# Column convolution recast as 64×64 array tiles with per-batch half swaps, together with a reordered channel pipeline and load schedule

A Trainium2 kernel in Tile, reviewed for correctness before it was run.

## The reference

~~~python
import numpy as np
import jax
import jax.numpy as jnp
def _softmax(x, axis=-1):
    return jax.nn.softmax(x, axis=axis)
def _gelu(x):
    return jax.nn.gelu(x, approximate=True)
def _silu(x):
    return jax.nn.silu(x)
def _sigmoid(x):
    return jax.nn.sigmoid(x)
def _layernorm(x, axis=-1, eps=1e-5):
    m = jnp.mean(x, axis=axis, keepdims=True)
    v = jnp.var(x, axis=axis, keepdims=True)
    return (x - m) / jnp.sqrt(v + eps)
def _scatter_add(tgt, idx, src, axis=0):
    return tgt.at[idx].add(src)
def _segment_sum(src, seg, n):
    return jax.ops.segment_sum(src, seg, n)
kernel_name = 'mk_conv_seq_d2_conv_nhwc256_4ca787'
def setup_inputs(seed: int = 0):
    np.random.seed(seed)
    _w = jnp.asarray
    def _rec_inputs():
        import jax
        import jax.numpy as jnp
        _gk = jax.random.key(seed)
        x = -0.0003929 + 0.9999 * jax.random.normal(jax.random.fold_in(_gk, 1), (4, 64, 256, 256), jnp.float32)
        return x
    x = _rec_inputs()
    def _L0_conv_setup():
        import jax, jax.numpy as jnp
        import numpy as np
        import math
        B, D_MODEL, EMB, ORDER, SEQ = (4, 64, 33, 64, 256)
        TARGET, FAST_PCT, SLOW_PCT = (0.01, 0.3, 1.5)
        def _pos_emb(L, emb_dim):
            t = jnp.linspace(0.0, 1.0, L)[None, :, None]
            bands = (emb_dim - 1) // 2
            t_r = jnp.linspace(0.0, L - 1.0, L)[None, :, None]
            w = 2.0 * math.pi * t_r / L
            f = jnp.linspace(0.0001, bands - 1.0, bands)[None, None]
            zc = jnp.exp(-1j * f * w)
            z = jnp.concatenate([t, zc.real, zc.imag], axis=-1)
            return (z.astype(jnp.float32), t.astype(jnp.float32))
        def _implicit_filter(z, w1, b1, w2, b2, w3, b3, wo, freq, t, deltas):
            h = jnp.sin(freq * (z @ w1 + b1))
            h = jnp.sin(freq * (h @ w2 + b2))
            h = jnp.sin(freq * (h @ w3 + b3))
            h = h @ wo
            decay = jnp.exp(-t * jnp.abs(deltas))
            return h * decay
        key = jax.random.key(seed)
        ks = jax.random.split(key, 24)
        z, _ = _pos_emb(SEQ, EMB)
        def lin(k, fan_in, fan_out):
            return jax.random.normal(k, (fan_in, fan_out), jnp.float32) / np.sqrt(fan_in)
        inp = {'x': jax.random.normal(ks[0], (B, D_MODEL, SEQ, SEQ), jnp.float32), 'z': z, 'Xw1': lin(ks[1], EMB, ORDER), 'Xb1': jax.random.normal(ks[2], (ORDER,), jnp.float32) * 0.02, 'Xw2': lin(ks[3], ORDER, ORDER), 'Xb2': jax.random.normal(ks[4], (ORDER,), jnp.float32) * 0.02, 'Xw3': lin(ks[5], ORDER, ORDER), 'Xb3': jax.random.normal(ks[6], (ORDER,), jnp.float32) * 0.02, 'Xwo': lin(ks[7], ORDER, D_MODEL), 'Xfreq': jnp.ones((1, ORDER), jnp.float32), 'Yw1': lin(ks[8], EMB, ORDER), 'Yb1': jax.random.normal(ks[9], (ORDER,), jnp.float32) * 0.02, 'Yw2': lin(ks[10], ORDER, ORDER), 'Yb2': jax.random.normal(ks[11], (ORDER,), jnp.float32) * 0.02, 'Yw3': lin(ks[12], ORDER, ORDER), 'Yb3': jax.random.normal(ks[13], (ORDER,), jnp.float32) * 0.02, 'Ywo': lin(ks[14], ORDER, D_MODEL), 'Yfreq': jnp.ones((1, ORDER), jnp.float32), 'bias': jax.random.normal(ks[15], (D_MODEL,), jnp.float32), 'L': SEQ}
        return inp
    _L0_conv_all = _L0_conv_setup()
    _L0_conv_in = {k: v for k, v in _L0_conv_all.items() if k in ('z', 'Xw1', 'Xb1', 'Xw2', 'Xb2', 'Xw3', 'Xb3', 'Xwo', 'Xfreq', 'Yw1', 'Yb1', 'Yw2', 'Yb2', 'Yw3', 'Yb3', 'Ywo', 'Yfreq', 'bias', )}
    del _L0_conv_all
    def _L1_conv_setup():
        import jax, jax.numpy as jnp
        import numpy as np
        BN_EPS = 1e-05
        key = jax.random.key(seed)
        k1, k2 = jax.random.split(key)
        B, P, S, D = (8, 64, 256, 256)
        x = jax.random.normal(k1, (B, P, S, D), dtype=jnp.float32)
        std = np.sqrt(2.0 / (S * S)).astype(np.float32)
        weights = jax.random.normal(k2, (P, S, S), dtype=jnp.float32) * std
        gamma = jnp.ones((P,), dtype=jnp.float32)
        beta = jnp.zeros((P,), dtype=jnp.float32)
        return {'x': x, 'weights': weights, 'gamma': gamma, 'beta': beta}
    _L1_conv_all = _L1_conv_setup()
    _L1_conv_in = {k: v for k, v in _L1_conv_all.items() if k in ('weights', 'gamma', 'beta', )}
    del _L1_conv_all
    return {
        "x": x,
        "L0_conv_z": _L0_conv_in["z"],
        "L0_conv_Xw1": _L0_conv_in["Xw1"],
        "L0_conv_Xb1": _L0_conv_in["Xb1"],
        "L0_conv_Xw2": _L0_conv_in["Xw2"],
        "L0_conv_Xb2": _L0_conv_in["Xb2"],
        "L0_conv_Xw3": _L0_conv_in["Xw3"],
        "L0_conv_Xb3": _L0_conv_in["Xb3"],
        "L0_conv_Xwo": _L0_conv_in["Xwo"],
        "L0_conv_Xfreq": _L0_conv_in["Xfreq"],
        "L0_conv_Yw1": _L0_conv_in["Yw1"],
        "L0_conv_Yb1": _L0_conv_in["Yb1"],
        "L0_conv_Yw2": _L0_conv_in["Yw2"],
        "L0_conv_Yb2": _L0_conv_in["Yb2"],
        "L0_conv_Yw3": _L0_conv_in["Yw3"],
        "L0_conv_Yb3": _L0_conv_in["Yb3"],
        "L0_conv_Ywo": _L0_conv_in["Ywo"],
        "L0_conv_Yfreq": _L0_conv_in["Yfreq"],
        "L0_conv_bias": _L0_conv_in["bias"],
        "L1_conv_weights": _L1_conv_in["weights"],
        "L1_conv_gamma": _L1_conv_in["gamma"],
        "L1_conv_beta": _L1_conv_in["beta"],
    }
def reference(x, L0_conv_z, L0_conv_Xw1, L0_conv_Xb1, L0_conv_Xw2, L0_conv_Xb2, L0_conv_Xw3, L0_conv_Xb3, L0_conv_Xwo, L0_conv_Xfreq, L0_conv_Yw1, L0_conv_Yb1, L0_conv_Yw2, L0_conv_Yb2, L0_conv_Yw3, L0_conv_Yb3, L0_conv_Ywo, L0_conv_Yfreq, L0_conv_bias, L1_conv_weights, L1_conv_gamma, L1_conv_beta):
    import jax
    import jax.numpy as jnp
    def _L0_conv_ref(x, z, Xw1, Xb1, Xw2, Xb2, Xw3, Xb3, Xwo, Xfreq, Yw1, Yb1, Yw2, Yb2, Yw3, Yb3, Ywo, Yfreq, bias, L):
        import jax, jax.numpy as jnp
        import numpy as np
        import math
        B, D_MODEL, EMB, ORDER, SEQ = (4, 64, 33, 64, 256)
        TARGET, FAST_PCT, SLOW_PCT = (0.01, 0.3, 1.5)
        def _pos_emb(L, emb_dim):
            t = jnp.linspace(0.0, 1.0, L)[None, :, None]
            bands = (emb_dim - 1) // 2
            t_r = jnp.linspace(0.0, L - 1.0, L)[None, :, None]
            w = 2.0 * math.pi * t_r / L
            f = jnp.linspace(0.0001, bands - 1.0, bands)[None, None]
            zc = jnp.exp(-1j * f * w)
            z = jnp.concatenate([t, zc.real, zc.imag], axis=-1)
            return (z.astype(jnp.float32), t.astype(jnp.float32))
        def _implicit_filter(z, w1, b1, w2, b2, w3, b3, wo, freq, t, deltas):
            h = jnp.sin(freq * (z @ w1 + b1))
            h = jnp.sin(freq * (h @ w2 + b2))
            h = jnp.sin(freq * (h @ w3 + b3))
            h = h @ wo
            decay = jnp.exp(-t * jnp.abs(deltas))
            return h * decay
        d_model = x.shape[1]
        t = jnp.linspace(0.0, 1.0, L)[None, :, None].astype(jnp.float32)
        max_dec = math.log(TARGET) / FAST_PCT
        min_dec = math.log(TARGET) / SLOW_PCT
        deltas = jnp.linspace(min_dec, max_dec, d_model)[None, None].astype(jnp.float32)
        hx = _implicit_filter(z, Xw1, Xb1, Xw2, Xb2, Xw3, Xb3, Xwo, Xfreq, t, deltas)
        hy = _implicit_filter(z, Yw1, Yb1, Yw2, Yb2, Yw3, Yb3, Ywo, Yfreq, t, deltas)
        k = jnp.einsum('ijk,imk->ijmk', hx, hy)[0]
        k = jnp.transpose(k, (2, 0, 1))
        fft_size = 2 * L
        k_f = jnp.fft.rfft2(k, s=(fft_size, fft_size)) / fft_size
        u_f = jnp.fft.rfft2(x.astype(jnp.float32), s=(fft_size, fft_size))
        y = jnp.fft.irfft2(u_f * k_f, s=(fft_size, fft_size))[..., :L, :L]
        out = y + x * bias[:, None, None]
        return out.astype(x.dtype)
    def _L1_conv_ref(x, weights, gamma, beta):
        import jax, jax.numpy as jnp
        import numpy as np
        BN_EPS = 1e-05
        D = x.shape[-1]
        inv_dim = 1.0 / jnp.sqrt(jnp.asarray(D, dtype=x.dtype))
        scores = jnp.einsum('bpsd,bptd->bpst', x, x) * inv_dim
        red = jnp.sum(scores * weights[None], axis=-1, keepdims=True)
        y = x + red
        mean = jnp.mean(y, axis=(0, 2, 3), keepdims=True)
        var = jnp.var(y, axis=(0, 2, 3), keepdims=True)
        y_hat = (y - mean) * jax.lax.rsqrt(var + BN_EPS)
        return y_hat * gamma[None, :, None, None] + beta[None, :, None, None]
    def _gn(v, G=32, eps=1e-5):
        B_, H_, W_, C_ = v.shape
        g = v.reshape(B_, H_, W_, G, C_ // G)
        m = jnp.mean(g, axis=(1, 2, 4), keepdims=True)
        s = jnp.var(g, axis=(1, 2, 4), keepdims=True)
        return ((g - m) / jnp.sqrt(s + eps)).reshape(v.shape)
    def _ln_c(v, eps=1e-6):
        m = jnp.mean(v, axis=-1, keepdims=True)
        s = jnp.var(v, axis=-1, keepdims=True)
        return (v - m) / jnp.sqrt(s + eps)
    def _ln_t(v, eps=1e-5):
        m = jnp.mean(v, axis=-1, keepdims=True)
        s = jnp.var(v, axis=-1, keepdims=True)
        return (v - m) / jnp.sqrt(s + eps)
    def _to_tokens(v):
        B_, H_, W_, C_ = v.shape
        return v.reshape(B_, H_ * W_, C_)
    def _from_tokens(t, like):
        return t.reshape(like.shape)
    x = _L0_conv_ref(x, L0_conv_z, L0_conv_Xw1, L0_conv_Xb1, L0_conv_Xw2, L0_conv_Xb2, L0_conv_Xw3, L0_conv_Xb3, L0_conv_Xwo, L0_conv_Xfreq, L0_conv_Yw1, L0_conv_Yb1, L0_conv_Yw2, L0_conv_Yb2, L0_conv_Yw3, L0_conv_Yb3, L0_conv_Ywo, L0_conv_Yfreq, L0_conv_bias, 256)
    x = _L1_conv_ref(x, L1_conv_weights, L1_conv_gamma, L1_conv_beta)
    return x
_drawn_inputs = setup_inputs
def setup_inputs(seed=0):
    import zlib
    import numpy as np
    out = dict(_drawn_inputs(seed))
    spreads = {'L0_conv_Xfreq': (1.0, 0.6),
     'L0_conv_Yfreq': (1.0, 0.6),
     'L1_conv_gamma': (1.0, 0.2),
     'L1_conv_beta': (0.0, 0.1)}
    factors = {'L0_conv_Xb1': 8.0,
     'L0_conv_Xb2': 8.0,
     'L0_conv_Xb3': 8.0,
     'L0_conv_Yb1': 8.0,
     'L0_conv_Yb2': 8.0,
     'L0_conv_Yb3': 8.0}
    for name, (base, spread) in spreads.items():
        noise = np.random.default_rng([zlib.crc32(name.encode()), seed]).standard_normal(out[name].shape)
        drawn = base * np.exp(spread * noise) if base else spread * noise
        out[name] = jnp.asarray(drawn.astype(out[name].dtype))
    for name, factor in factors.items():
        out[name] = (out[name] * factor).astype(out[name].dtype)
    return out
~~~

## The kernel before

This version passed the check below.

~~~python
import math
from contextlib import ExitStack
import concourse.bass as bass
import concourse.tile as tile
from concourse import bass_isa, mybir
from concourse._compat import with_exitstack
F32 = mybir.dt.float32
AF = mybir.ActivationFunctionType
ALU = mybir.AluOpType
RED = bass_isa.ReduceOp
PSUM = bass.MemoryType.PSUM
DRAM = bass.MemoryType.DRAM
B, C, S = 4, 64, 256
P = 128
EMB = 33
FFT = 2 * S
GW = S + P
BN_EPS = 1e-5
PI2_A = 6.28125
PI2_B = 0.0019340515136718750
PI2_C = 2.0 * math.pi - PI2_A - PI2_B
ROUND = 1.5 * 2.0**23
PI_IN = 3.1415925
@with_exitstack
def conv_scores_bn_kernel(
    ctx: ExitStack,
    tc: tile.TileContext,
    x: bass.AP,
    xT: bass.AP,
    wl: bass.AP,
    zT: bass.AP,
    fw: bass.AP,
    fb: bass.AP,
    decay: bass.AP,
    chan: bass.AP,
    eye: bass.AP,
    out: bass.AP,
):
    nc = tc.nc
    const = ctx.enter_context(tc.tile_pool(name="const", bufs=1))
    dram = ctx.enter_context(tc.tile_pool(name="dram", bufs=1, space=DRAM))
    ld = ctx.enter_context(tc.tile_pool(name="ld", bufs=3))
    wk = ctx.enter_context(tc.tile_pool(name="wk", bufs=2))
    sm = ctx.enter_context(tc.tile_pool(name="sm", bufs=3))
    xs, xts, ws, hs = {}, {}, {}, {}
    def load_x(c):
        xin = ld.tile([P, 2, B, S], F32, tag="xin", name=f"xin_{c}")
        nc.sync.dma_start(xin, x[c])
        xt = ld.tile([P, 2, B, S], F32, tag="xt", name=f"xt_{c}")
        nc.sync.dma_start(xt, xT[c])
        w = ld.tile([P, 4, P], F32, tag="w", name=f"w_{c}")
        nc.sync.dma_start(w, wl[c])
        xs[c], xts[c], ws[c] = xin, xt, w
    zT_sb = const.tile([EMB, S], F32, name="zT_sb")
    nc.sync.dma_start(zT_sb, zT)
    fw_sb = const.tile([P, 4, P], F32, name="fw_sb")
    nc.scalar.dma_start(fw_sb, fw)
    fb_sb = const.tile([P, 4], F32, name="fb_sb")
    nc.sync.dma_start(fb_sb, fb)
    decay_sb = const.tile([P, S], F32, name="decay_sb")
    nc.scalar.dma_start(decay_sb, decay)
    chan_sb = const.tile([P, 3, C], F32, name="chan_sb")
    nc.scalar.dma_start(chan_sb.rearrange("p a c -> p (a c)"), chan.to_broadcast([P, 3 * C]))
    eye_sb = const.tile([P, P], F32, name="eye_sb")
    nc.scalar.dma_start(eye_sb, eye)
    eps = const.tile([P, 1], F32, name="eps")
    nc.vector.memset(eps, BN_EPS)
    gam = const.tile([P, C], F32, name="gam")
    nc.vector.tensor_scalar(gam, chan_sb[:, 1, :], -0.5, None, ALU.mult)
    g_sb = const.tile([P, GW], F32, name="g_sb")
    nc.vector.memset(g_sb[:, :P], 0.0)
    load_x(0)
    g_dram = dram.tile([P, GW], F32, name="g_dram")
    with tc.tile_pool(name="fps", bufs=2, space=PSUM) as fps:
        rhs = zT_sb
        for layer in range(3):
            K = rhs.shape[0]
            ph = fps.tile([P, S], F32, tag="ph", name=f"ph_{layer}")
            nc.tensor.matmul(ph, lhsT=fw_sb[:K, layer, :], rhs=rhs, start=True, stop=True)
            a = wk.tile([P, S], F32, tag="fa", name=f"fa_{layer}")
            nc.vector.tensor_scalar(
                a, ph, fb_sb[:, layer : layer + 1], fb_sb[:, 3:4], ALU.add, ALU.mult
            )
            k = wk.tile([P, S], F32, tag="fk", name=f"fk_{layer}")
            nc.vector.tensor_scalar(k, a, 1.0 / (2.0 * math.pi), ROUND, ALU.mult, ALU.add)
            nc.vector.tensor_scalar(k, k, ROUND, None, ALU.subtract)
            for part in (PI2_A, PI2_B, PI2_C):
                nc.vector.scalar_tensor_tensor(a, k, -part, a, ALU.mult, ALU.add)
            nc.vector.tensor_scalar(a, a, PI_IN, -PI_IN, ALU.min, ALU.max)
            h = wk.tile([P, S], F32, tag="fh", name=f"fh_{layer}")
            nc.scalar.activation(h, a, AF.Sin)
            rhs = h
        ph = fps.tile([P, S], F32, tag="ph", name="ph_out")
        nc.tensor.matmul(ph, lhsT=fw_sb[:, 3, :], rhs=rhs, start=True, stop=True)
        nc.vector.tensor_tensor(g_sb[:, P:], ph, decay_sb, ALU.mult)
        nc.sync.dma_start(g_dram, g_sb)
    def load_h(c):
        toep = ld.tile([P, 2, S], F32, tag="toep", name=f"toep_{c}")
        src = bass.AP(
            g_dram.tensor, g_dram.offset + c * GW + 1, [[1, P], [C * GW, 2], [1, S]]
        )
        nc.sync.dma_start(toep, src)
        hs[c] = toep
    ps1 = ctx.enter_context(tc.tile_pool(name="ps1", bufs=2, space=PSUM))
    ps2 = ctx.enter_context(tc.tile_pool(name="ps2", bufs=3, space=PSUM))
    psg = ctx.enter_context(tc.tile_pool(name="psg", bufs=3, space=PSUM))
    st8 = {}
    def conv_rows(c, z, bs):
        xin, toep = xs[c], hs[c]
        for b in bs:
            p1 = ps1.tile([P, 2, S], F32, tag="p1", name=f"p1_{c}_{b}")
            for m in range(2):
                cols = bass.ts(m, P)
                nc.tensor.matmul(
                    p1[:, m, :], lhsT=xin[:, 0, b, cols], rhs=toep[:, 0, :],
                    start=True, stop=False,
                )
                nc.tensor.matmul(
                    p1[:, m, P:], lhsT=xin[:, 1, b, cols], rhs=toep[:, 0, :P],
                    start=False, stop=True,
                )
            nc.scalar.copy(z[:, :, b, :], p1)
    def conv_cols(c, z, h, mo, last=False):
        xt, toep, x0 = xts[c], hs[c], st8[c][0]
        bs = slice(2 * h, 2 * h + 2)
        p2 = ps2.tile([P, 2, S], F32, tag="p2", name=f"p2_{c}_{h}_{mo}")
        for k in range(mo + 1):
            nc.tensor.matmul(
                p2, lhsT=toep[:, 1, bass.ts(mo - k, P)], rhs=z[:, k, bs, :],
                start=(k == 0), stop=(k == mo),
            )
        nc.vector.scalar_tensor_tensor(
            x0[:, mo, bs, :], xt[:, mo, bs, :], chan_sb[:, 0, c : c + 1], p2,
            ALU.mult, ALU.add,
        )
        if last:
            del xs[c], xts[c], hs[c]
    def begin(c):
        x0 = wk.tile([P, 2, B, S], F32, tag="x0", name=f"x0_{c}", bufs=3)
        red0 = sm.tile([P, B], F32, tag="red0", name=f"red0_{c}")
        sp = wk.tile([P, B, 2, P], F32, tag="sp", name=f"sp_{c}")
        pr = wk.tile([P, B, 2, P], F32, tag="pr", name=f"pr_{c}")
        rd = wk.tile([P, B, S], F32, tag="rd", name=f"rd_{c}")
        st8[c] = (x0, red0, sp, pr, rd)
    def gram(c, b):
        x0, red0, _, pr, _ = st8[c]
        w = ws[c]
        g = psg.tile([P, 3, P], F32, tag="g", name=f"g_{c}_{b}")
        for k in range(2):
            nc.tensor.matmul(
                g[:, 0:2, :], lhsT=x0[:, k, b, :P], rhs=x0[:, k, b, :],
                start=(k == 0), stop=(k == 1),
            )
        for k in range(2):
            nc.tensor.matmul(
                g[:, 2, :], lhsT=x0[:, k, b, P:], rhs=x0[:, k, b, P:],
                start=(k == 0), stop=(k == 1),
            )
        junk = wk.tile([P, 2, P], F32, tag="junk", name=f"junk_{c}_{b}")
        nc.vector.scalar_tensor_tensor(
            junk, g[:, 0:2, :], 1.0 / math.sqrt(S), w[:, 0:2, :],
            ALU.mult, ALU.mult, accum_out=red0[:, b : b + 1],
        )
        nc.vector.scalar_tensor_tensor(
            pr[:, b], g[:, 1:3, :], 1.0 / math.sqrt(S), w[:, 2:4, :], ALU.mult, ALU.mult
        )
    def spread(c, b):
        _, red0, sp, _, _ = st8[c]
        nc.scalar.activation(sp[:, b, 0, :], eye_sb, AF.Identity, scale=red0[:, b : b + 1])
    def all_sum(c):
        _, _, sp, pr, rd = st8[c]
        nc.vector.tensor_tensor(sp[:, :, 1, :], pr[:, :, 0, :], pr[:, :, 1, :], ALU.add)
        nc.gpsimd.partition_all_reduce(
            rd.rearrange("p b s -> p (b s)"), sp.rearrange("p b k s -> p (b k s)"), P, RED.add
        )
    def add_red(c, m):
        x0, _, _, _, rd = st8[c]
        nc.vector.tensor_tensor(x0[:, m], x0[:, m], rd, ALU.add)
    def part_stats(c):
        x0 = st8[c][0]
        bst = sm.tile([P, 4, 6], F32, tag="bst", name=f"bst_{c}")
        for m in range(2):
            for h in range(2):
                nc.vector.bn_stats(bst[:, 2 * m + h, :], x0[:, m, 2 * h : 2 * h + 2, :])
        return bst
    def stats(c, bst):
        mv = sm.tile([P, 3], F32, tag="mv", name=f"mv_{c}")
        nc.vector.bn_aggr(mv[:, 0:2], bst.rearrange("p n s -> p (n s)"))
        tot = sm.tile([P, 2], F32, tag="tot", name=f"tot_{c}")
        nc.gpsimd.partition_all_reduce(tot[:, 0:1], mv[:, 0:1], P, RED.add)
        d = sm.tile([P, 2], F32, tag="d", name=f"d_{c}")
        nc.scalar.activation(d[:, 0:1], tot[:, 0:1], AF.Identity, scale=-1.0 / P)
        nc.scalar.activation(d[:, 1:2], mv[:, 0:1], AF.Identity, bias=d[:, 0:1])
        nc.scalar.activation(mv[:, 2:3], d[:, 1:2], AF.Identity, scale=d[:, 1:2], bias=mv[:, 1:2])
        nc.gpsimd.partition_all_reduce(tot[:, 1:2], mv[:, 2:3], P, RED.add)
        r = sm.tile([P, 1], F32, tag="r", name=f"r_{c}")
        nc.scalar.activation(r, tot[:, 1:2], AF.Sqrt, bias=eps, scale=1.0 / P)
        v = sm.tile([P, 1], F32, tag="v", name=f"v_{c}")
        nc.scalar.activation(v, tot[:, 1:2], AF.Identity, bias=eps, scale=1.0 / P)
        return d, v, r
    def scale_shift(c, d, v, r):
        nc.vector.reciprocal(r, r)
        u = sm.tile([P, 1], F32, tag="u", name=f"u_{c}")
        nc.vector.tensor_scalar(u, v, r, r, ALU.mult, ALU.mult)
        nc.vector.tensor_scalar(u, u, -3.0, r, ALU.add, ALU.mult)
        g = sm.tile([P, 1], F32, tag="g", name=f"g_{c}")
        nc.vector.tensor_tensor(g, u, gam[:, c : c + 1], ALU.mult)
        sh = sm.tile([P, 1], F32, tag="sh", name=f"sh_{c}")
        nc.vector.scalar_tensor_tensor(
            sh, g, d[:, 0:1], chan_sb[:, 2, c : c + 1], ALU.mult, ALU.add
        )
        return g, sh
    def finish(c, g, sh, m, o):
        nc.scalar.activation(o[:, m], st8[c][0][:, m], AF.Identity, bias=sh, scale=g)
        nc.scalar.dma_start(out[c, :, m], o[:, m])
    load_h(0)
    load_x(1)
    load_h(1)
    ctx.enter_context(tc.manual_schedule())
    for c in range(C + 2):
        p, q = c - 1, c - 2
        if c + 2 < C:
            load_x(c + 2)
            load_h(c + 2)
        if 0 <= p < C:
            spread(p, 3)
            all_sum(p)
        if c < C:
            begin(c)
            z = wk.tile([P, 2, B, S], F32, tag="z", name=f"z_{c}")
            conv_rows(c, z, (0, 1, 2, 3))
        if q >= 0:
            d, v, r = stats(q, part_stats(q))
        if c < C:
            conv_cols(c, z, 0, 0)
            conv_cols(c, z, 0, 1)
        if 0 <= p < C:
            add_red(p, 0)
        if c < C:
            conv_cols(c, z, 1, 0)
        if 0 <= p < C:
            add_red(p, 1)
        if c < C:
            conv_cols(c, z, 1, 1, last=True)
        if q >= 0:
            g, sh = scale_shift(q, d, v, r)
            o = wk.tile([P, 2, B, S], F32, tag="o", name=f"o_{q}")
            finish(q, g, sh, 0, o)
            finish(q, g, sh, 1, o)
            del st8[q], ws[q]
        if c < C:
            for b in range(B):
                gram(c, b)
                if b < B - 1:
                    spread(c, b)
def kernel(**inputs):
    import numpy as np
    import concourse.bacc as bacc
    from concourse.bass_utils import run_bass_kernel_spmd
    a = {k: np.asarray(v) for k, v in inputs.items()}
    t = np.linspace(0.0, 1.0, S).astype(np.float32)
    low, high = math.log(0.01) / 1.5, math.log(0.01) / 0.3
    deltas = np.abs(np.linspace(low, high, C)).astype(np.float32)
    dec = np.exp(-(deltas[:, None] * t[None])).astype(np.float32)
    decay = np.concatenate([dec, dec / np.float32(FFT)], 0)
    fw = np.zeros((P, 4, P), np.float32)
    fb = np.zeros((P, 4), np.float32)
    for i, n in enumerate("XY"):
        lo, hi = i * C, (i + 1) * C
        fw[:EMB, 0, lo:hi] = a[f"L0_conv_{n}w1"]
        fw[lo:hi, 1, lo:hi] = a[f"L0_conv_{n}w2"]
        fw[lo:hi, 2, lo:hi] = a[f"L0_conv_{n}w3"]
        fw[lo:hi, 3, lo:hi] = a[f"L0_conv_{n}wo"]
        for j, b in enumerate(("b1", "b2", "b3")):
            fb[lo:hi, j] = a[f"L0_conv_{n}{b}"]
        fb[lo:hi, 3] = a[f"L0_conv_{n}freq"][0]
    xb = a["x"].reshape(B, C, 2, P, 2, P)
    w = a["L1_conv_weights"].reshape(C, 2, P, 2, P)
    wl = np.stack(
        [w[:, 0, :, 0], w[:, 0, :, 1], w[:, 1, :, 0].swapaxes(1, 2), w[:, 1, :, 1].swapaxes(1, 2)],
        2,
    )
    arrays = {
        "x": xb[:, :, :, ::-1, :, ::-1].transpose(1, 3, 2, 0, 4, 5).reshape(C, P, 2, B, S),
        "xT": xb.transpose(1, 5, 4, 0, 2, 3).reshape(C, P, 2, B, S),
        "wl": wl,
        "zT": a["L0_conv_z"][0].T,
        "fw": fw,
        "fb": fb,
        "decay": decay,
        "chan": np.concatenate(
            [a["L0_conv_bias"], a["L1_conv_gamma"], a["L1_conv_beta"]]
        )[None],
        "eye": np.eye(P, dtype=np.float32),
    }
    arrays = {f"in_{k}": np.ascontiguousarray(v) for k, v in arrays.items()}
    nc = bacc.Bacc("TRN2", target_bir_lowering=False, num_devices=1)
    args = [
        nc.dram_tensor(k, v.shape, mybir.dt.from_np(v.dtype), kind="ExternalInput").ap()
        for k, v in arrays.items()
    ]
    o = nc.dram_tensor("out", (C, P, 2, B, S), F32, kind="ExternalOutput").ap()
    with tile.TileContext(nc) as tc:
        conv_scores_bn_kernel(tc, *args, o)
    r = run_bass_kernel_spmd(nc, [arrays], core_ids=[0])
    y = r.results[0]["out"]
    return np.ascontiguousarray(y.transpose(3, 0, 4, 2, 1).reshape(B, C, S, S))
~~~

## The change

The column pass multiplied by a triangular Toeplitz matrix in 128-wide blocks, which spends array time on zero blocks. The new version cuts it into 64×64 blocks, issues only the ten non-zero ones per batch, and groups them in fours that fill the four 64×64 tiles of the array. Half-block swaps `RS` and `CS`, applied on the host to the inputs and undone on the output, place the four products of a step on different tiles. Row convolutions now run one channel ahead, loads are split by tensor with their own prefetch distance, and the statistics chain is broken into stages that interleave with other work.

~~~diff
--- before.py
+++ after.py
@@ -14,8 +14,10 @@
 P = 128
 EMB = 33
 FFT = 2 * S
 GW = S + P
+H = P // 2
+RS, CS = (0, 1, 0, 1), (0, 0, 1, 1)
 BN_EPS = 1e-5
 PI2_A = 6.28125
 PI2_B = 0.0019340515136718750
 PI2_C = 2.0 * math.pi - PI2_A - PI2_B
@@ -45,13 +47,17 @@
     xs, xts, ws, hs = {}, {}, {}, {}
     def load_x(c):
         xin = ld.tile([P, 2, B, S], F32, tag="xin", name=f"xin_{c}")
         nc.sync.dma_start(xin, x[c])
+        xs[c] = xin
+    def load_xt(c):
         xt = ld.tile([P, 2, B, S], F32, tag="xt", name=f"xt_{c}")
         nc.sync.dma_start(xt, xT[c])
+        xts[c] = xt
+    def load_w(c):
         w = ld.tile([P, 4, P], F32, tag="w", name=f"w_{c}")
         nc.sync.dma_start(w, wl[c])
-        xs[c], xts[c], ws[c] = xin, xt, w
+        ws[c] = w
     zT_sb = const.tile([EMB, S], F32, name="zT_sb")
     nc.sync.dma_start(zT_sb, zT)
     fw_sb = const.tile([P, 4, P], F32, name="fw_sb")
     nc.scalar.dma_start(fw_sb, fw)
@@ -69,8 +75,10 @@
     nc.vector.tensor_scalar(gam, chan_sb[:, 1, :], -0.5, None, ALU.mult)
     g_sb = const.tile([P, GW], F32, name="g_sb")
     nc.vector.memset(g_sb[:, :P], 0.0)
     load_x(0)
+    load_xt(0)
+    load_w(0)
     g_dram = dram.tile([P, GW], F32, name="g_dram")
     with tc.tile_pool(name="fps", bufs=2, space=PSUM) as fps:
         rhs = zT_sb
         for layer in range(3):
@@ -95,16 +103,20 @@
         nc.vector.tensor_tensor(g_sb[:, P:], ph, decay_sb, ALU.mult)
         nc.sync.dma_start(g_dram, g_sb)
     def load_h(c):
         toep = ld.tile([P, 2, S], F32, tag="toep", name=f"toep_{c}")
-        src = bass.AP(
-            g_dram.tensor, g_dram.offset + c * GW + 1, [[1, P], [C * GW, 2], [1, S]]
-        )
-        nc.sync.dma_start(toep, src)
+        row = g_dram.offset + c * GW
+        nc.sync.dma_start(
+            toep[:, 0, :], bass.AP(g_dram.tensor, row + 1, [[1, P], [1, S]])
+        )
+        row += C * GW
+        nc.sync.dma_start(
+            toep[:, 1, :], bass.AP(g_dram.tensor, row + 1 + H, [[0, 2], [1, H], [1, S]])
+        )
         hs[c] = toep
     ps1 = ctx.enter_context(tc.tile_pool(name="ps1", bufs=2, space=PSUM))
-    ps2 = ctx.enter_context(tc.tile_pool(name="ps2", bufs=3, space=PSUM))
-    psg = ctx.enter_context(tc.tile_pool(name="psg", bufs=3, space=PSUM))
+    ps2 = ctx.enter_context(tc.tile_pool(name="ps2", bufs=4, space=PSUM))
+    psg = ctx.enter_context(tc.tile_pool(name="psg", bufs=2, space=PSUM))
     st8 = {}
     def conv_rows(c, z, bs):
         xin, toep = xs[c], hs[c]
         for b in bs:
@@ -119,23 +131,43 @@
                     p1[:, m, P:], lhsT=xin[:, 1, b, cols], rhs=toep[:, 0, :P],
                     start=False, stop=True,
                 )
             nc.scalar.copy(z[:, :, b, :], p1)
-    def conv_cols(c, z, h, mo, last=False):
-        xt, toep, x0 = xts[c], hs[c], st8[c][0]
-        bs = slice(2 * h, 2 * h + 2)
-        p2 = ps2.tile([P, 2, S], F32, tag="p2", name=f"p2_{c}_{h}_{mo}")
-        for k in range(mo + 1):
+    even = [((0, 0), (1, 0)), ((2, 0), (3, 0)), ((2, 2), (3, 2))]
+    steps = []
+    for u in (0, 2):
+        for pair in even:
+            steps.append([(u + v, ij) for ij in pair for v in range(2)])
+    for u, w in (
+        ((0, (1, 1)), (0, (2, 1))),
+        ((0, (3, 1)), (2, (1, 1))),
+        ((0, (3, 3)), (2, (3, 1))),
+        ((2, (3, 3)), (2, (2, 1))),
+    ):
+        steps.append([(b + v, ij) for b, ij in (u, w) for v in range(2)])
+    order = [t for step in steps for t in step]
+    first, last = {}, {}
+    for n, (b, (i, _)) in enumerate(order):
+        first.setdefault((b, i % 2), n)
+        last[(b, i % 2)] = n
+    def conv_cols(c, z):
+        xt, toep, x0 = xts.pop(c), hs.pop(c), st8[c][0]
+        xs.pop(c)
+        p2 = [ps2.tile([P, 2, S], F32, tag="p2", name=f"p2_{c}_{b}") for b in range(B)]
+        for n, (b, (i, j)) in enumerate(order):
+            ri = bass.ts((j + RS[b]) % 2, H)
+            ro = bass.ts((i + CS[b]) % 2, H)
             nc.tensor.matmul(
-                p2, lhsT=toep[:, 1, bass.ts(mo - k, P)], rhs=z[:, k, bs, :],
-                start=(k == 0), stop=(k == mo),
-            )
-        nc.vector.scalar_tensor_tensor(
-            x0[:, mo, bs, :], xt[:, mo, bs, :], chan_sb[:, 0, c : c + 1], p2,
-            ALU.mult, ALU.add,
-        )
-        if last:
-            del xs[c], xts[c], hs[c]
+                p2[b][ro, i // 2, :],
+                lhsT=toep[ri, 1, bass.ts(i - j, H)], rhs=z[ri, j // 2, b, :],
+                start=(first[(b, i % 2)] == n), stop=(last[(b, i % 2)] == n),
+                skip_group_check=True,
+            )
+        for b in range(B):
+            nc.vector.scalar_tensor_tensor(
+                x0[:, :, b, :], xt[:, :, b, :], chan_sb[:, 0, c : c + 1], p2[b],
+                ALU.mult, ALU.add,
+            )
     def begin(c):
         x0 = wk.tile([P, 2, B, S], F32, tag="x0", name=f"x0_{c}", bufs=3)
         red0 = sm.tile([P, B], F32, tag="red0", name=f"red0_{c}")
         sp = wk.tile([P, B, 2, P], F32, tag="sp", name=f"sp_{c}")
@@ -187,18 +219,22 @@
         mv = sm.tile([P, 3], F32, tag="mv", name=f"mv_{c}")
         nc.vector.bn_aggr(mv[:, 0:2], bst.rearrange("p n s -> p (n s)"))
         tot = sm.tile([P, 2], F32, tag="tot", name=f"tot_{c}")
         nc.gpsimd.partition_all_reduce(tot[:, 0:1], mv[:, 0:1], P, RED.add)
+        return mv, tot
+    def stats2(c, mv, tot):
         d = sm.tile([P, 2], F32, tag="d", name=f"d_{c}")
         nc.scalar.activation(d[:, 0:1], tot[:, 0:1], AF.Identity, scale=-1.0 / P)
         nc.scalar.activation(d[:, 1:2], mv[:, 0:1], AF.Identity, bias=d[:, 0:1])
         nc.scalar.activation(mv[:, 2:3], d[:, 1:2], AF.Identity, scale=d[:, 1:2], bias=mv[:, 1:2])
         nc.gpsimd.partition_all_reduce(tot[:, 1:2], mv[:, 2:3], P, RED.add)
+        return d
+    def root(c, tot):
         r = sm.tile([P, 1], F32, tag="r", name=f"r_{c}")
         nc.scalar.activation(r, tot[:, 1:2], AF.Sqrt, bias=eps, scale=1.0 / P)
         v = sm.tile([P, 1], F32, tag="v", name=f"v_{c}")
         nc.scalar.activation(v, tot[:, 1:2], AF.Identity, bias=eps, scale=1.0 / P)
-        return d, v, r
+        return v, r
     def scale_shift(c, d, v, r):
         nc.vector.reciprocal(r, r)
         u = sm.tile([P, 1], F32, tag="u", name=f"u_{c}")
         nc.vector.tensor_scalar(u, v, r, r, ALU.mult, ALU.mult)
@@ -215,35 +251,46 @@
         nc.scalar.dma_start(out[c, :, m], o[:, m])
     load_h(0)
     load_x(1)
     load_h(1)
+    load_xt(1)
+    load_w(1)
+    load_x(2)
+    load_h(2)
     ctx.enter_context(tc.manual_schedule())
+    zs = {}
+    def begin_rows(c):
+        zs[c] = wk.tile([P, 2, B, S], F32, tag="z", name=f"z_{c}")
+    begin_rows(0)
+    conv_rows(0, zs[0], range(B))
     for c in range(C + 2):
         p, q = c - 1, c - 2
         if c + 2 < C:
-            load_x(c + 2)
-            load_h(c + 2)
+            load_w(c + 2)
+            load_xt(c + 2)
+        if c + 3 < C:
+            load_x(c + 3)
+            load_h(c + 3)
         if 0 <= p < C:
             spread(p, 3)
             all_sum(p)
+        if q >= 0:
+            mv, tot = stats(q, part_stats(q))
         if c < C:
             begin(c)
-            z = wk.tile([P, 2, B, S], F32, tag="z", name=f"z_{c}")
-            conv_rows(c, z, (0, 1, 2, 3))
+            conv_cols(c, zs.pop(c))
+        if c + 1 < C:
+            begin_rows(c + 1)
+            conv_rows(c + 1, zs[c + 1], (0, 1, 2))
         if q >= 0:
-            d, v, r = stats(q, part_stats(q))
-        if c < C:
-            conv_cols(c, z, 0, 0)
-            conv_cols(c, z, 0, 1)
+            d = stats2(q, mv, tot)
+        if c + 1 < C:
+            conv_rows(c + 1, zs[c + 1], (3,))
         if 0 <= p < C:
             add_red(p, 0)
-        if c < C:
-            conv_cols(c, z, 1, 0)
-        if 0 <= p < C:
             add_red(p, 1)
-        if c < C:
-            conv_cols(c, z, 1, 1, last=True)
         if q >= 0:
+            v, r = root(q, tot)
             g, sh = scale_shift(q, d, v, r)
             o = wk.tile([P, 2, B, S], F32, tag="o", name=f"o_{q}")
             finish(q, g, sh, 0, o)
             finish(q, g, sh, 1, o)
@@ -273,17 +320,20 @@
         fw[lo:hi, 3, lo:hi] = a[f"L0_conv_{n}wo"]
         for j, b in enumerate(("b1", "b2", "b3")):
             fb[lo:hi, j] = a[f"L0_conv_{n}{b}"]
         fb[lo:hi, 3] = a[f"L0_conv_{n}freq"][0]
-    xb = a["x"].reshape(B, C, 2, P, 2, P)
+    xb = a["x"].reshape(B, C, 2, P, 2, 2, H)
+    xi = xb[:, :, :, ::-1, :, :, ::-1]
+    xi = np.stack([np.roll(xi[b], RS[b], 4) for b in range(B)])
+    xo = np.stack([np.roll(xb[b], CS[b], 4) for b in range(B)])
     w = a["L1_conv_weights"].reshape(C, 2, P, 2, P)
     wl = np.stack(
         [w[:, 0, :, 0], w[:, 0, :, 1], w[:, 1, :, 0].swapaxes(1, 2), w[:, 1, :, 1].swapaxes(1, 2)],
         2,
     )
     arrays = {
-        "x": xb[:, :, :, ::-1, :, ::-1].transpose(1, 3, 2, 0, 4, 5).reshape(C, P, 2, B, S),
-        "xT": xb.transpose(1, 5, 4, 0, 2, 3).reshape(C, P, 2, B, S),
+        "x": xi.transpose(1, 3, 2, 0, 4, 5, 6).reshape(C, P, 2, B, S),
+        "xT": xo.transpose(1, 5, 6, 4, 0, 2, 3).reshape(C, P, 2, B, S),
         "wl": wl,
         "zT": a["L0_conv_z"][0].T,
         "fw": fw,
         "fb": fb,
@@ -302,6 +352,8 @@
     o = nc.dram_tensor("out", (C, P, 2, B, S), F32, kind="ExternalOutput").ap()
     with tile.TileContext(nc) as tc:
         conv_scores_bn_kernel(tc, *args, o)
     r = run_bass_kernel_spmd(nc, [arrays], core_ids=[0])
-    y = r.results[0]["out"]
-    return np.ascontiguousarray(y.transpose(3, 0, 4, 2, 1).reshape(B, C, S, S))
+    y = r.results[0]["out"].reshape(C, 2, H, 2, B, S)
+    y = y.transpose(4, 0, 5, 3, 1, 2)
+    y = np.stack([np.roll(y[b], CS[b], 3) for b in range(B)])
+    return np.ascontiguousarray(y.reshape(B, C, S, S))
~~~

## The check

The check is the build for the chip, then a run in the instruction-level simulator with its race detector on. The run must end, and the outputs must be finite and agree with the reference within bounds. The ways it can end:

A. it passes
B. a data race: two accesses to the same memory (SBUF, PSUM or DRAM) that nothing orders, a PSUM bank conflict among them
C. a semaphore race: a wait that different increments can meet, or an increment or clear that is not ordered with a wait and can change what the wait sees
D. deadlock or hang: instructions wait on each other for ever, whether the build finds the cycle, the simulator stops, or the run times out
E. NaN or inf turns up in an output or on the way
F. wrong values: finite, but they differ from the reference by more than the check allows
G. a read of memory that was never written or still holds another tile's data, or an access out of bounds
H. the build refuses the kernel: no space, an operand or instruction that the hardware rules do not allow, or a check of the builder such as low-precision accumulation
I. the chip stops the program with an error

## The review, before the run

**Load slots (least trust).** `toep` has three slots. Trip c issues `load_h(c + 3)`, which needs the slot of `toep_c`. `conv_rows(c)` read that tile one trip earlier, but `conv_cols(c, zs.pop(c))` reads it later in the same trip, so this write waits on work that follows it in the text.
- If `manual_schedule` fixes order per engine, the SP queue only stalls. `load_h(c + 3)` is the last load of the trip. `conv_cols(c)` needs `toep_c`, `z_c` and p2 slots, and its drain needs `xt_c`. None of these comes from a later SP instruction, so there is no cycle.
- If it fixed one global order, the build would deadlock at c = 0. Nothing shown demands a global order.

The other loads point backward:
- `xin_{c+3}` replaces `xin_c`, last read by `conv_rows(c)` in trip c-1, or before the loop for c = 0.
- `xt_{c+2}` and `w_{c+2}` replace those of c-1, finished in trip c-1.

**Other slots.**
- `z` has two: `z_{c+1}` replaces `z_{c-1}`, already consumed.
- `x0` has three, for c, c-1 and c-2; `finish(c-3)` ran in trip c-1.
- PSUM is 2 + 4 + 2 = 8 banks. Each p2 is 2×256 fp32, exactly one bank. The four p2 tiles are first written in allocation order (steps 0 and 3).

**Toeplitz halves.** The source starts at `row + 1 + H`, so partition 64r+q, column s holds h[s-(63-q)]. With s = 64(i-j)+t and input column 64j+63-q, the tap is output column minus input column. The largest index is 1+64+63+255 = 383 = GW-1. Negative taps fall in the zeroed first 128 entries.

**DMA shape.** The destination is [128,256] and the source is [2,64,256]: the same 32768 elements in the same order, but different ranks. A strict shape check would refuse this, which is a real but smaller doubt.

**Block coverage.** Each batch gets (0,0),(1,0),(2,0),(3,0),(2,2),(3,2),(1,1),(2,1),(3,1),(3,3), so 40 matmuls in all. Each step hits four distinct (ri, ro) pairs. For example, step 7 has b0 (1,1), b1 (0,1), b2 (1,0), b3 (0,0). No step writes one bank and quadrant from two row tiles. A bank's change of row tile always has at least one whole step in between.

**Accumulation bits.** `first` is keyed by `(b, i % 2)`. The PSUM page of the Trainium skill says a start clears the whole bank over the written quadrants. So (0,0) clears both column halves of its 64 partitions, and (2,0) without start overwrites cleared columns. The (1,0)/(3,0) pair works the same way in the other two quadrants. `skip_group_check=True` covers the shared group.

**Operands.** `lhsT` and `rhs` both start at `ri`, partition 0 or 64, with K = M = 64 and N = 256. The tile position follows from the start partitions. The dtype stays fp32.

**Host layout.** `xi[b]` rolls axis 4, the half axis, and reverses within H, matching `(j + RS[b]) % 2`. `xo` rolls the same axis by `CS`, matching `ro`. The output roll on axis 3 is the half axis after the transpose, and a roll of 0 or 1 over two halves undoes itself. The Gram sum runs over the permuted column axis, so order does not matter. `rd` is equal on all partitions, and the statistics are order-free.

**PSUM hand-over.** The vector engine reads p2[b] only after that bank's last matmul. The matmuls still running write other banks. The next channel waits for the drain.

**Pipeline order.** `stats`, `stats2` and `root` keep their producer order across the vector, Pool and scalar engines. Guards at `c + 1 < C` and `c + 3 < C` match the `pop` calls. Every `toep`, `z`, p2 and `x0` byte is written before it is read. The arithmetic is the same sum in a different order.

Chances: A 54%, B 5%, C 1%, D 20%, E 1%, F 6%, G 3%, H 9%, I 1%.

Forecast: A.

## The result

The version failed with a data race.

~~~text
PsumBankConflict: PSUM bank conflict (core 0): PE WRITE(p2_0_0_208) and the earlier PE WRITE(p2_0_0_208) both use PSUM bank 2, partitions 64-95, and nothing orders them: the earlier instruction is PE instruction #31 and engine PE is only synchronized with PE instructions through #20. PSUM collision: two Tensor Engine matmuls from different row tiles (stationary operands at SBUF partitions 0 and 64, tiling mode 64x64) write the same PSUM bank quadrant (partitions 64-127 and 64-127) without ordering. The PE array runs different row tiles of one tiling mode concurrently; on trn2 this is NRT error 1004 (PSUM_COLLISION) at 4 or more fp32 columns per matmul and silently wrong sums at 1-2 columns. Order the two with a semaphore wait, or put them on different banks. (neuron-cc's scheduler fences such pairs, in a pass concourse does not run; Tile serializes the accesses to each PSUM bank.)
Prior Instruction I-222 :  PE Matmult out=[dt.float32@p2_0_0_208_set+33024:[[512, 64], [1, 256]]] in=[dt.float32@z_0_169_set+1024:[[2048, 64], [1, 256]], dt.float32@toep_0_150_set+320:[[512, 64], [1, 64]]] start_tensor_calc=False stop_tensor_calc=False tile_size=(64, 64) tile_position=(0, 64) 
Current Instruction I-236 :  PE Matmult out=[dt.float32@p2_0_0_208_set+32768:[[512, 64], [1, 256]]] in=[dt.float32@z_0_169_set+131072:[[2048, 64], [1, 256]], dt.float32@toep_0_150_set+33024:[[512, 64], [1, 64]]] start_tensor_calc=False stop_tensor_calc=False tile_size=(64, 64) tile_position=(64, 64) 
~~~

## The repair

A later version passed the same check. Against the failing version:

~~~diff
--- before.py
+++ after.py
@@ -16,7 +16,7 @@
 FFT = 2 * S
 GW = S + P
 H = P // 2
-RS, CS = (0, 1, 0, 1), (0, 0, 1, 1)
+BLK = ((0, 1), (3, 2))
 BN_EPS = 1e-5
 PI2_A = 6.28125
 PI2_B = 0.0019340515136718750
@@ -46,7 +46,7 @@
     sm = ctx.enter_context(tc.tile_pool(name="sm", bufs=3))
     xs, xts, ws, hs = {}, {}, {}, {}
     def load_x(c):
-        xin = ld.tile([P, 2, B, S], F32, tag="xin", name=f"xin_{c}")
+        xin = ld.tile([P, 2, 2, 4, P], F32, tag="xin", name=f"xin_{c}")
         nc.sync.dma_start(xin, x[c])
         xs[c] = xin
     def load_xt(c):
@@ -116,57 +116,53 @@
     ps1 = ctx.enter_context(tc.tile_pool(name="ps1", bufs=2, space=PSUM))
     ps2 = ctx.enter_context(tc.tile_pool(name="ps2", bufs=4, space=PSUM))
     psg = ctx.enter_context(tc.tile_pool(name="psg", bufs=2, space=PSUM))
-    st8 = {}
-    def conv_rows(c, z, bs):
-        xin, toep = xs[c], hs[c]
-        for b in bs:
-            p1 = ps1.tile([P, 2, S], F32, tag="p1", name=f"p1_{c}_{b}")
-            for m in range(2):
-                cols = bass.ts(m, P)
-                nc.tensor.matmul(
-                    p1[:, m, :], lhsT=xin[:, 0, b, cols], rhs=toep[:, 0, :],
-                    start=True, stop=False,
-                )
-                nc.tensor.matmul(
-                    p1[:, m, P:], lhsT=xin[:, 1, b, cols], rhs=toep[:, 0, :P],
-                    start=False, stop=True,
-                )
-            nc.scalar.copy(z[:, :, b, :], p1)
-    even = [((0, 0), (1, 0)), ((2, 0), (3, 0)), ((2, 2), (3, 2))]
-    steps = []
-    for u in (0, 2):
-        for pair in even:
-            steps.append([(u + v, ij) for ij in pair for v in range(2)])
-    for u, w in (
-        ((0, (1, 1)), (0, (2, 1))),
-        ((0, (3, 1)), (2, (1, 1))),
-        ((0, (3, 3)), (2, (3, 1))),
-        ((2, (3, 3)), (2, (2, 1))),
-    ):
-        steps.append([(b + v, ij) for b, ij in (u, w) for v in range(2)])
-    order = [t for step in steps for t in step]
-    first, last = {}, {}
-    for n, (b, (i, _)) in enumerate(order):
-        first.setdefault((b, i % 2), n)
-        last[(b, i % 2)] = n
+    st8, zs = {}, {}
+    def conv_rows(c, t):
+        xin, toep, z = xs[c], hs[c], zs[c]
+        u, js = t // 2, 2 * (t % 2)
+        p1 = ps1.tile([P, 2, S], F32, tag="p1", name=f"p1_{c}_{t}")
+        for j in range(2):
+            nc.tensor.matmul(
+                p1[:, j, :], lhsT=xin[:, 0, u, js + j, :], rhs=toep[:, 0, :],
+                start=True, stop=False,
+            )
+            nc.tensor.matmul(
+                p1[:, j, P:], lhsT=xin[:, 1, u, js + j, :], rhs=toep[:, 0, :P],
+                start=False, stop=True,
+            )
+        nc.scalar.copy(z[:, js : js + 2, u, :], p1)
+    quarters = [
+        [(BLK[mo][h], j, mo, h) for mo in range(2) for j in range(BLK[mo][h] + 1)]
+        for h in range(2)
+    ]
     def conv_cols(c, z):
         xt, toep, x0 = xts.pop(c), hs.pop(c), st8[c][0]
         xs.pop(c)
-        p2 = [ps2.tile([P, 2, S], F32, tag="p2", name=f"p2_{c}_{b}") for b in range(B)]
-        for n, (b, (i, j)) in enumerate(order):
-            ri = bass.ts((j + RS[b]) % 2, H)
-            ro = bass.ts((i + CS[b]) % 2, H)
-            nc.tensor.matmul(
-                p2[b][ro, i // 2, :],
-                lhsT=toep[ri, 1, bass.ts(i - j, H)], rhs=z[ri, j // 2, b, :],
-                start=(first[(b, i % 2)] == n), stop=(last[(b, i % 2)] == n),
-                skip_group_check=True,
-            )
-        for b in range(B):
-            nc.vector.scalar_tensor_tensor(
-                x0[:, :, b, :], xt[:, :, b, :], chan_sb[:, 0, c : c + 1], p2[b],
-                ALU.mult, ALU.add,
-            )
+        xv = x0.rearrange("p m (u v) s -> p m v u s", v=2)
+        xtv = xt.rearrange("p m (u v) s -> p m v u s", v=2)
+        p2 = {
+            (mo, v): ps2.tile([P, 2, S], F32, tag="p2", name=f"p2_{c}_{mo}_{v}")
+            for mo in range(2) for v in range(2)
+        }
+        done = 0
+        for n in range(len(quarters[0])):
+            for h in range(2):
+                i, j, mo, _ = quarters[h][n]
+                for v in range(2):
+                    rows = bass.ts(v, H)
+                    nc.tensor.matmul(
+                        p2[mo, v][bass.ts(h, H)],
+                        lhsT=toep[rows, 1, bass.ts(i - j, H)], rhs=z[rows, j, :, :],
+                        start=(j == 0), stop=(j == i),
+                    )
+            rest = {q[2] for h in range(2) for q in quarters[h][n + 1 :]}
+            while done < 2 and done not in rest:
+                for v in range(2):
+                    nc.vector.scalar_tensor_tensor(
+                        xv[:, done, v], xtv[:, done, v], chan_sb[:, 0, c : c + 1], p2[done, v],
+                        ALU.mult, ALU.add,
+                    )
+                done += 1
     def begin(c):
         x0 = wk.tile([P, 2, B, S], F32, tag="x0", name=f"x0_{c}", bufs=3)
         red0 = sm.tile([P, B], F32, tag="red0", name=f"red0_{c}")
@@ -257,11 +253,11 @@
     load_x(2)
     load_h(2)
     ctx.enter_context(tc.manual_schedule())
-    zs = {}
     def begin_rows(c):
-        zs[c] = wk.tile([P, 2, B, S], F32, tag="z", name=f"z_{c}")
+        zs[c] = wk.tile([P, 4, 2, S], F32, tag="z", name=f"z_{c}")
     begin_rows(0)
-    conv_rows(0, zs[0], range(B))
+    for t in range(4):
+        conv_rows(0, t)
     for c in range(C + 2):
         p, q = c - 1, c - 2
         if c + 2 < C:
@@ -280,11 +276,12 @@
             conv_cols(c, zs.pop(c))
         if c + 1 < C:
             begin_rows(c + 1)
-            conv_rows(c + 1, zs[c + 1], (0, 1, 2))
+            for t in range(3):
+                conv_rows(c + 1, t)
         if q >= 0:
             d = stats2(q, mv, tot)
         if c + 1 < C:
-            conv_rows(c + 1, zs[c + 1], (3,))
+            conv_rows(c + 1, 3)
         if 0 <= p < C:
             add_red(p, 0)
             add_red(p, 1)
@@ -321,18 +318,17 @@
         for j, b in enumerate(("b1", "b2", "b3")):
             fb[lo:hi, j] = a[f"L0_conv_{n}{b}"]
         fb[lo:hi, 3] = a[f"L0_conv_{n}freq"][0]
-    xb = a["x"].reshape(B, C, 2, P, 2, 2, H)
-    xi = xb[:, :, :, ::-1, :, :, ::-1]
-    xi = np.stack([np.roll(xi[b], RS[b], 4) for b in range(B)])
-    xo = np.stack([np.roll(xb[b], CS[b], 4) for b in range(B)])
+    xi = a["x"].reshape(2, 2, C, 2, P, 4, H)[:, :, :, :, ::-1, :, ::-1]
+    blk = np.array(BLK).T.reshape(-1)
+    xo = a["x"].reshape(B, C, S, 4, H)[:, :, :, blk].reshape(B, C, S, 2, 2, H)
     w = a["L1_conv_weights"].reshape(C, 2, P, 2, P)
     wl = np.stack(
         [w[:, 0, :, 0], w[:, 0, :, 1], w[:, 1, :, 0].swapaxes(1, 2), w[:, 1, :, 1].swapaxes(1, 2)],
         2,
     )
     arrays = {
-        "x": xi.transpose(1, 3, 2, 0, 4, 5, 6).reshape(C, P, 2, B, S),
-        "xT": xo.transpose(1, 5, 6, 4, 0, 2, 3).reshape(C, P, 2, B, S),
+        "x": xi.transpose(2, 4, 3, 0, 5, 1, 6).reshape(C, P, 2, 2, 4, P),
+        "xT": xo.transpose(1, 3, 5, 4, 0, 2).reshape(C, P, 2, B, S),
         "wl": wl,
         "zT": a["L0_conv_z"][0].T,
         "fw": fw,
@@ -354,6 +350,6 @@
         conv_scores_bn_kernel(tc, *args, o)
     r = run_bass_kernel_spmd(nc, [arrays], core_ids=[0])
     y = r.results[0]["out"].reshape(C, 2, H, 2, B, S)
-    y = y.transpose(4, 0, 5, 3, 1, 2)
-    y = np.stack([np.roll(y[b], CS[b], 3) for b in range(B)])
+    y = y.transpose(4, 0, 5, 1, 3, 2).reshape(B, C, S, 4, H)
+    y = y[:, :, :, np.argsort(blk)]
     return np.ascontiguousarray(y.reshape(B, C, S, S))
~~~

## Why

**What collided.** The offsets in the message name both matmuls. A row of `p2` holds 512 fp32 and a row of `z` holds 2048.
- I-222 writes at 33024 = 64·512 + 256. It reads `toep` at 320 = 256 + 64 and `z` at 1024. That is batch 0, block (3,2), at `tile_position=(0, 64)`.
- I-236 writes at 32768 = 64·512. It reads `toep` at 33024 = 64·512 + 256 and `z` at 131072 = 64·2048. That is batch 0, block (1,1), at `tile_position=(64, 64)`.

In `order` these are n = 10 and n = 24, and the instruction names are also 14 apart. Both write partitions 64–127 of the bank of `p2_0_0`, from row tiles 0 and 64. Their columns are disjoint (256–511 and 0–255), but the rule concerns the bank and quadrant, not the bytes.

**Why nothing orders them.** The 40 matmuls come from one loop that issues only `nc.tensor.matmul`; any wait among them would have to come from Tile. A "step" is a Python list and emits no wait. Four filter matmuls and the sixteen of `conv_rows(0, ...)` make 20. Counted from one, n = 10 is then #31, as the message says. The last known synchronization, #20, fits the copies into `z` that `conv_cols` waits for. At I-236 no wait that PE has passed covers a column matmul.

**Why the design leads there.** `ri = bass.ts((j + RS[b]) % 2, H)` picks the row tile from the parity of j, and `p2[b]` sums over j. Every output block with i ≥ 1 therefore takes products from both row tiles into one accumulator. `RS` only swaps which parity goes where. The first 24 matmuls all have even j, so each batch stays on one row tile. n = 24 is the first odd j, and the first report falls there. The nearest such changes are n = 22 to 30 in batch 2 and n = 23 to 31 in batch 3, where the code of `conv_cols` asks for no wait either.

**The repair.** `rows = bass.ts(v, H)` selects the row tile, and `p2[mo, v]` selects the bank by the same v, so within one channel's column pass each bank is written from one row tile only. This needs every block of a batch on one partition half. The new `z` shape, `conv_rows` with `xin[:, 0, u, js + j, :]`, and the host array `xi` provide that. The two column halves h still share a bank, but in different quadrants. Each (bank, half) now holds one accumulation group covering its columns, with `start=(j == 0), stop=(j == i)`, so `skip_group_check=True` goes. This removes the hazard and does not hide it.

**What has nothing to do with it.** `BLK` gives each column half five products per row tile. The `done`/`rest` loop places each bank pair's drain right after the step with its last product. `xo` and the output permutation follow `BLK`. The load order, `load_h`, the statistics split and the pool sizes are the same in the failing and the passing version.

**Not settled.** The message says "Tile serializes the accesses to each PSUM bank", yet no such order existed here. Whether `tc.manual_schedule()`, `skip_group_check=True` or the treatment of one engine's own writes explains that is not shown. Whether the failing version's values were right is not shown either.

## On a chip

It could do harm: the Trainium skill's PSUM page reports that two matmul writes from different row tiles of one tiling mode into one bank and quadrant raise error 1004 at four or more columns, and these have 256. Whether this pair would overlap in time is not shown, since 13 matmuls lie between them and the Trainium skill's TensorE page finds that matmuls start and finish in program order. The hazard is real, but harm from this exact spacing was not run.

## The review in hindsight

The review looked at the right hazard and closed it with "No step writes one bank and quadrant from two row tiles. A bank's change of row tile always has at least one whole step in between." Both sentences are true of the issue order. What went unchecked is whether a step is a barrier.

In the code it is not: `order = [t for step in steps for t in step]` flattens the steps, and the message shows that Tile added no wait that orders the two writes. The sentence admits that a bank does change row tile, and that needs an order between the two writes, which the review did not show. The formula for `ri`, which depends on j while `p2[b]` sums over j, shows that every batch makes the change. B was given 5%.

The 20% for a deadlock and the 9% for a refusal rested on `load_h(c + 3)` waiting for later work and on the differing ranks of the DMA. The later passing version keeps both lines unchanged, so neither was a fault. The slot counts and the tile positions agree with what the runs show. The start-bit argument was not tested: the failing run gave no values, and the repair uses other groups.

## What to carry to other kernels

When a matmul is cut into array tiles, list for each PSUM bank and quadrant the row tile (start partition of the stationary operand) of every matmul that writes it. If a second row tile of one tiling mode appears, look for a semaphore wait or an explicit drain between the two; distance in issue order does not count as one for the checker, and disjoint columns do not help. A sum whose contraction blocks sit on different partition halves meets this problem when separate row-tile matmuls add into one bank and quadrant. Giving each bank a single row tile, as the repair does, takes away such pairs; a bank that is later reused from another row tile still has to be checked for a wait or an explicit drain.
